# A change to a kernel

A Trainium2 kernel in Tile for eight cores. Each change is traced through the code before it is run; then its result is given, and at the end why.

## The inputs

From the reference program:

~~~python
kernel_name = 'mk_adj_ffn_d1_adj_r2_82391d'
~~~

The reference program's inputs, by name, type and shape, before any split over the cores:

~~~text
x: bfloat16 [3327, 256]
adj: bfloat16 [3327, 3327]
L0_gnn_weight: bfloat16 [256, 256]
L0_gnn_bias: bfloat16 [256]
L0_ffn_gate_w: bfloat16 [8, 256]
L0_ffn_w1: bfloat16 [8, 768, 256]
L0_ffn_w3: bfloat16 [8, 768, 256]
L0_ffn_w2: bfloat16 [8, 256, 768]
L0_ffn_sw1: bfloat16 [1536, 256]
L0_ffn_sw3: bfloat16 [1536, 256]
L0_ffn_sw2: bfloat16 [256, 1536]
~~~

## The kernel

This version passes the check below.

~~~python
import contextlib
from concourse import bass, mybir
from concourse.libnrt import PhysicalAddress, get_dma_mask_from_physical, physical_to_logical_core_id
BF = mybir.dt.bfloat16
F32 = mybir.dt.float32
ACT = mybir.ActivationFunctionType
OP = mybir.AluOpType
AX = mybir.AxisListType
ENG = mybir.EngineType
NODE = 128
N = 3327
D = 256
NT = 26
ROWS = 416
TP = 104
NJ = 4
HR = 208
E = 8
CAP = 128
EPS = 1e-5
def input_shard_spec():
    ex = (("core_a", "core_b", "hbm"), None, None)
    return {
        "L0_ffn_w1": ex,
        "L0_ffn_w3": ex,
        "L0_ffn_w2": ex,
        "L0_ffn_sw1": (("core_b", "hbm"), "core_a"),
        "L0_ffn_sw3": (("core_b", "hbm"), "core_a"),
        "L0_ffn_sw2": ("core_a", ("core_b", "hbm")),
    }
def kernel(tc, ins, outs):
    nc = tc.nc
    groups = [list(range(8))]
    x, adj, out = ins["x"], ins["adj"], outs[0]
    with contextlib.ExitStack() as st_, contextlib.ExitStack() as st_g, contextlib.ExitStack() as st_c:
        cst = st_.enter_context(tc.sbuf_pool(name="const", bufs=1))
        wp = st_.enter_context(tc.sbuf_pool(name="wts", bufs=1))
        wk = st_.enter_context(tc.sbuf_pool(name="work", bufs=1))
        pp = st_.enter_context(tc.psum_pool(name="ps", bufs=1))
        gk = st_g.enter_context(tc.sbuf_pool(name="gnn", bufs=1))
        st_.enter_context(tc.manual_schedule())
        def bank(shape, dt=F32, nm="ps"):
            return pp.tile(shape, dt, name=nm, tag="ps", bufs=6)
        def bank2(shape, dt=F32, nm="acc"):
            return pp.tile(shape, dt, name=nm, tag="acc", bufs=2)
        xt = gk.tile([128, NT, D], BF, name="xt")
        an = gk.tile([TP, NJ, N], BF, name="an")
        w1r = gk.tile([128, 6, D], BF, name="w1r")
        w3r = gk.tile([128, 6, D], BF, name="w3r")
        w2r = wk.tile([128, 2, 768], BF, name="w2r")
        s1r = gk.tile([128, 3, 128], BF, name="s1r")
        s3r = gk.tile([128, 3, 128], BF, name="s3r")
        s2r = gk.tile([128, 384], BF, name="s2r")
        xo = wk.tile([TP, NJ, D], BF, name="xo")
        gw = cst.tile([E, D], BF, name="gw")
        wg = cst.tile([128, 2, D], BF, name="wg")
        bg = cst.tile([TP, D], BF, name="bg")
        ln_chunks = [(g, min(g + 4, NT)) for g in range(0, NT, 4)]
        def load_x(eng, a, b):
            eng.dma_start(out=xt[:, a:b, :], in_=x[a * 128:b * 128, :].rearrange("(t p) d -> p t d", p=128))
        load_x(nc.scalar, 0, 4)
        load_x(nc.scalar, 4, 8)
        pid = nc.sync.partition_id()
        start = nc.s_assert_within(pid * ROWS - pid // 7, 0, N - ROWS, skip_runtime_bounds_check_because="the core index is in range(8)")
        arows = adj[bass.ds(start, ROWS), :].rearrange("(j p) k -> p j k", p=TP)
        def load_adj(h, a, b):
            nc.sync.dma_start(out=an[:, 2 * h:2 * h + 2, a:b], in_=arows[:, 2 * h:2 * h + 2, a:b])
        load_adj(0, 0, 1024)
        load_x(nc.sync, 8, 14)
        load_adj(0, 1024, 2048)
        load_x(nc.sync, 14, 20)
        load_adj(0, 2048, N)
        load_x(nc.sync, 20, 25)
        nc.sync.dma_start(out=s1r[:], in_=ins["L0_ffn_sw1"].rearrange("(p j) d -> p j d", j=3))
        nc.sync.dma_start(out=s3r[:], in_=ins["L0_ffn_sw3"].rearrange("(p j) d -> p j d", j=3))
        nc.sync.dma_start(out=s2r[:], in_=ins["L0_ffn_sw2"][:, :])
        load_adj(1, 0, 1664)
        load_adj(1, 1664, N)
        nc.sync.dma_start(out=xo[:], in_=x[bass.ds(start, ROWS), :].rearrange("(j p) d -> p j d", p=TP))
        nc.sync.dma_start(out=w1r[:], in_=ins["L0_ffn_w1"].rearrange("o (p j) d -> p (o j) d", j=6))
        nc.sync.dma_start(out=w3r[:], in_=ins["L0_ffn_w3"].rearrange("o (p j) d -> p (o j) d", j=6))
        nc.sync.dma_start(out=w2r[:], in_=ins["L0_ffn_w2"].rearrange("o (k p) h -> p (o k) h", p=128))
        ident = cst.tile([128, 128], BF, name="ident")
        nc.gpsimd.memset(ident[:], 1.0)
        nc.gpsimd.affine_select(out=ident[:], in_=ident[:], compare_op=OP.is_equal, fill=0.0, base=0, pattern=[[-1, 128]], channel_multiplier=1)
        nc.gpsimd.dma_start(out=xt[:127, 25, :], in_=x[25 * 128:N, :])
        nc.gpsimd.dma_start(out=wg[:], in_=ins["L0_gnn_weight"].rearrange("(k p) f -> p k f", p=128))
        nc.gpsimd.dma_start(out=bg[:], in_=ins["L0_gnn_bias"][:].unsqueeze(0).to_broadcast([TP, D]))
        nc.gpsimd.dma_start(out=gw[:], in_=ins["L0_ffn_gate_w"][:, :])
        warm = bank([128, 8, 128], BF, "warm")
        for i in range(44):
            nc.tensor.transpose(warm[:, i % 8, :], ident[:], ident[:])
        ones = cst.tile([TP, TP], BF, name="ones")
        nc.gpsimd.memset(ones[:], 1.0)
        tri = cst.tile([TP, TP], BF, name="tri")
        nc.gpsimd.affine_select(out=tri[:], in_=ones[:], compare_op=OP.is_gt, fill=0.0, base=0, pattern=[[1, TP]], channel_multiplier=-1)
        slotb = cst.tile([TP, CAP], BF, name="slotb")
        nc.gpsimd.iota(slotb[:], pattern=[[1, CAP]], base=1, channel_multiplier=0, allow_small_or_imprecise_dtypes=True)
        io8 = cst.tile([TP, E], F32, name="io8")
        nc.gpsimd.iota(io8[:], pattern=[[1, E]], base=0, channel_multiplier=0, allow_small_or_imprecise_dtypes=True)
        tkb = cst.tile([128, ROWS], BF, name="tkb")
        nc.gpsimd.iota(tkb[:], pattern=[[1, ROWS]], base=-2 * TP, channel_multiplier=0, allow_small_or_imprecise_dtypes=True)
        wr = wk.tile([TP, NJ, E, 2], BF, name="wr")
        nc.gpsimd.iota(wr[:, :, :, 1], pattern=[[TP, NJ], [0, E]], base=-2 * TP, channel_multiplier=1, allow_small_or_imprecise_dtypes=True)
        epsc = cst.tile([128, 1], F32, name="epsc")
        nc.vector.memset(epsc[:], EPS)
        mvx = wk.tile([128, NT, 2], F32, name="mvx")
        nc.vector.memset(mvx[:, 25, :], 1.0)
        swT = wp.tile([128, 9, 128], BF, name="swT")
        exT = wp.tile([128, 36, 128], BF, name="exT")
        shw = wp.tile([128, 8, 9, 128], BF, name="shw")
        exA = [wp.tile([128, 8, 12, 128], BF, name=f"exA{i}") for i in range(2)]
        exB = wp.tile([128, 8, 12, 128], BF, name="exB")
        cc = st_c.enter_context(tc.collective(replica_groups=groups, shared_outs=[shw[:], exA[0][:], exA[1][:], exB[:]], sems=4))
        def exchange(i, dst, src):
            inc = cc.remote_dma_broadcast_einops(
                dst.rearrange("p r b f -> p r (b f)"), src.rearrange("p b f -> p (b f)"),
                remote_sem=cc.sems[i], repeat="R p f -> S p R f")
            cc.wait_inc(cc.sems[i], inc, acquire=[dst[:]])
        stx = wk.tile([128, NT, 6], F32, name="stx")
        rsx = wk.tile([128, NT], F32, name="rsx")
        nbx = wk.tile([128, NT], F32, name="nbx")
        kp = [128] * 25 + [127]
        how = ["papp", "papp", "papp", "papp", "papp", "pavv", "va"]
        def ln_stats(t):
            nc.vector.bn_stats(stx[:kp[t], t, :], xt[:kp[t], t, :])
            if t:
                ln_aggr(t - 1)
        def ln_aggr(t):
            nc.vector.bn_aggr(mvx[:kp[t], t, :], stx[:kp[t], t, :])
        def ln_sqrt(c):
            a, b = ln_chunks[c]
            nc.scalar.activation(rsx[:, a:b], mvx[:, a:b, 1], ACT.Sqrt, bias=epsc[:])
        def ln_scale(c):
            a, b = ln_chunks[c]
            nc.vector.reciprocal(rsx[:, a:b], rsx[:, a:b])
            nc.vector.scalar_tensor_tensor(nbx[:, a:b], mvx[:, a:b, 0], -1.0, rsx[:, a:b], OP.mult, OP.mult)
        def ln_apply(c, which):
            a, b = ln_chunks[c]
            for t in range(a, b):
                w = how[c][t - a]
                if w not in which:
                    continue
                p = kp[t]
                v, r, n = xt[:p, t, :], rsx[:p, t:t + 1], nbx[:p, t:t + 1]
                if w == "p":
                    nc.gpsimd.tensor_scalar(v, v, r, n, OP.mult, OP.add)
                elif w == "a":
                    nc.scalar.activation(v, v, ACT.Identity, bias=n, scale=r)
                else:
                    nc.vector.tensor_scalar(v, v, r, n, OP.mult, OP.add)
        G = [list(range(g, min(g + 4, NT))) for g in range(0, NT, 4)]
        zp = [pp.tile([128, 2, HR], F32, name=f"z{h}", tag="acc", bufs=2) for h in range(2)]
        tps, aTs = {}, {}
        def four(tp, n=4):
            return tp.rearrange("p a b -> p (a b)")[:, :n * HR].rearrange("p (u i) -> p u i", u=n)
        def T(h, g):
            tps[h, g] = tv = four(bank([128, 8, 128], BF, "tp"))
            for u, t in enumerate(G[g]):
                for j in range(2):
                    nc.tensor.transpose(tv[:kp[t], u, j * TP:(j + 1) * TP], an[:, 2 * h + j, t * 128:t * 128 + kp[t]], ident[:TP, :TP])
        def V(h, g, cp=None):
            cp = cp or nc.scalar.copy
            tv = tps.pop((h, g))
            aTs[h, g] = aT = gk.tile([128, 4, HR], BF, name="aT", tag="aT", bufs=10)
            if G[g][-1] == 25:
                cp(aT[:, 0, :], tv[:, 0, :])
                cp(aT[:127, 1, :], tv[:127, 1, :])
            else:
                cp(aT[:], tv)
        def Z(h, g):
            aT = aTs.pop((h, g))
            for u, t in enumerate(G[g]):
                for k in range(2):
                    nc.tensor.matmul(zp[h][:, k, :], lhsT=xt[:kp[t], t, k * 128:(k + 1) * 128], rhs=aT[:kp[t], u, :], start=(t == 0 and k == 0), stop=(t == NT - 1), skip_group_check=True)
        def transposes(dst, srcs, cp, bank=bank):
            tp = bank([128, 8, 128], BF, "tp")
            for i, s in enumerate(srcs):
                nc.tensor.transpose(tp[:, i, :], s, ident[:])
            cp(dst, tp[:, :len(srcs), :])
        x1 = wk.tile([TP, NJ, D], F32, name="x1")
        x1n = wk.tile([TP, NJ, D], BF, name="x1n")
        xT = wk.tile([128, 2, ROWS], BF, name="xT")
        s2 = wk.tile([TP, NJ, 6], F32, name="s2")
        mv = wk.tile([TP, NJ, 2], F32, name="mv")
        rs = wk.tile([TP, NJ], F32, name="rs")
        lg = wk.tile([TP, NJ, E], F32, name="lg")
        zTs, gps = {}, {}
        def z_out(h):
            zTs[h] = zT = wk.tile([128, 2, HR], BF, name="zT", tag="zT", bufs=2)
            nc.vector.tensor_copy(zT[:], zp[h][:])
        def zw(h):
            zT = zTs[h]
            gps[h] = gp = bank([128, 2, D], F32, "gp")
            for u in range(2):
                for k in range(2):
                    nc.tensor.matmul(gp[:TP, u, :], lhsT=zT[:, k, u * TP:(u + 1) * TP], rhs=wg[:, k, :], start=(k == 0), stop=(k == 1))
        def x1_stats(h):
            js = (2 * h, 2 * h + 1)
            for j in js:
                nc.vector.tensor_tensor(x1[:, j, :], gps[h][:TP, j - 2 * h, :], x1[:, j, :], OP.add)
            for j in js:
                nc.vector.bn_stats(s2[:, j, :], x1[:, j, :])
            for j in js:
                nc.vector.bn_aggr(mv[:, j, :], s2[:, j, :])
        def x1_norm(h):
            js = slice(2 * h, 2 * h + 2)
            nc.scalar.activation(rs[:, js], mv[:, js, 1], ACT.Sqrt, bias=epsc[:TP, :])
            nc.vector.reciprocal(rs[:, js], rs[:, js])
            for j in (2 * h, 2 * h + 1):
                nc.vector.tensor_scalar(x1n[:, j, :], x1[:, j, :], mv[:, j, 0:1], rs[:, j:j + 1], OP.subtract, OP.mult)
        def x1_T(h):
            tv = four((bank2 if h else bank)([128, 8, 128], BF, "tp"), 2)
            for k in range(2):
                for j in range(2):
                    nc.tensor.transpose(tv[:, k, j * TP:(j + 1) * TP], x1n[:, 2 * h + j, k * 128:(k + 1) * 128], ident[:TP, :TP])
            nc.vector.tensor_copy(xT[:, :, h * HR:(h + 1) * HR], tv)
        def gate(h):
            lps = (bank2 if h else bank)([128, 512], F32, "lps")
            for j in (2 * h, 2 * h + 1):
                for k in range(2):
                    nc.tensor.matmul(lps[:TP, j * E:(j + 1) * E], lhsT=xT[:, k, j * TP:(j + 1) * TP], rhs=gT[:, k, :], start=(k == 0), stop=(k == 1))
            js = slice(2 * h, 2 * h + 2)
            nc.vector.tensor_copy(lg[:, js, :], lps[:TP, 2 * h * E:(2 * h + 2) * E].rearrange("p (j e) -> p j e", j=2))
        mx = wk.tile([TP, NJ, 8], F32, name="mx")
        ix = wk.tile([TP, NJ, 8], mybir.dt.uint32, name="ix")
        def top2(h):
            for j in (2 * h, 2 * h + 1):
                nc.vector.max(mx[:, j, :], lg[:, j, :])
                nc.vector.max_index(ix[:, j, :], mx[:, j, :], lg[:, j, :])
        src = [w[:, hh * 3 + c, k * 128:(k + 1) * 128] for hh in range(2) for w in (w1r, w3r) for c in range(3) for k in range(2)]
        src += [w2r[:, k, j::6] for j in range(6) for k in range(2)]
        def own_T(g, cp=None):
            transposes(exT[:, 8 * g:min(8 * g + 8, 36), :], src[8 * g:8 * g + 8], cp or nc.scalar.copy, bank2)
            if g == 1:
                exchange(1, exA[0], exT[:, 0:12, :])
            elif g == 2:
                exchange(2, exA[1], exT[:, 12:24, :])
            elif g == 4:
                exchange(3, exB, exT[:, 24:36, :])
        def stats(a, b):
            for t in range(a, b):
                ln_stats(t)
        vcp = nc.vector.tensor_copy
        stats(0, 7)
        ln_sqrt(0)
        ln_scale(0)
        T(0, 0); T(0, 1)
        V(0, 0)
        ln_apply(0, "pa")
        stats(7, 11)
        ln_sqrt(1)
        V(0, 1)
        Z(0, 0)
        ln_scale(1)
        ln_apply(1, "pa")
        T(0, 2); T(0, 3)
        V(0, 2)
        Z(0, 1)
        stats(11, 15)
        ln_sqrt(2)
        ln_scale(2)
        ln_apply(2, "pa")
        V(0, 3)
        T(0, 4); T(0, 5)
        Z(0, 2)
        stats(15, 19)
        ln_sqrt(3)
        V(0, 4)
        ln_scale(3)
        ln_apply(3, "pa")
        T(0, 6)
        Z(0, 3)
        stats(19, 23)
        ln_sqrt(4)
        V(0, 5)
        ln_scale(4)
        ln_apply(4, "pa")
        stats(23, 26)
        ln_aggr(25)
        ln_sqrt(5)
        ln_sqrt(6)
        V(0, 6)
        ln_scale(5)
        ln_scale(6)
        ln_apply(5, "pav")
        ln_apply(6, "av")
        for j in range(NJ):
            nc.gpsimd.tensor_tensor(x1[:, j, :], xo[:, j, :], bg[:], OP.add)
        stp = [s1r[:, j, :] for j in range(3)] + [s3r[:, j, :] for j in range(3)] + [s2r[:, j::3] for j in range(3)]
        transposes(swT[:, 0:8, :], stp[0:8], vcp)
        tp = bank([128, 8, 128], BF, "tp")
        nc.tensor.transpose(tp[:, 0, :], stp[8], ident[:])
        gT = cst.tile([128, 2, E], BF, name="gT")
        for k in range(2):
            nc.tensor.transpose(tp[:, 1 + k, :E], gw[:, k * 128:(k + 1) * 128], ident[:E, :E])
        vcp(swT[:, 8, :], tp[:, 0, :])
        vcp(gT[:], tp[:, 1:3, :E])
        exchange(0, shw, swT)
        T(1, 0)
        V(1, 0)
        Z(0, 4)
        T(1, 1)
        V(1, 1, vcp)
        Z(0, 5)
        T(1, 2)
        V(1, 2)
        Z(0, 6)
        z_out(0)
        Z(1, 0)
        zw(0)
        x1_stats(0)
        T(1, 3)
        V(1, 3)
        Z(1, 1)
        T(1, 4)
        x1_norm(0)
        V(1, 4)
        Z(1, 2)
        T(1, 5); T(1, 6)
        V(1, 5); V(1, 6)
        Z(1, 3)
        x1_T(0)
        own_T(0)
        Z(1, 4)
        Z(1, 5)
        gate(0)
        top2(0)
        Z(1, 6)
        z_out(1)
        own_T(1)
        zw(1)
        x1_stats(1)
        own_T(2)
        x1_norm(1)
        st_g.close()
        fk = st_.enter_context(tc.sbuf_pool(name="ffn", bufs=1, reuse_waits="tile"))
        gsh = fk.tile([128, 12, ROWS], BF, name="gsh")
        hps = {}
        def shared_h(h, m):
            hs = slice(h * HR, (h + 1) * HR)
            hp = [bank([128, 2, HR], F32, f"h{v}") for v in range(2)]
            for v in range(2):
                for u in range(2):
                    q, jj = divmod(m + u, 3)
                    for k in range(2):
                        nc.tensor.matmul(hp[v][:, u, :], lhsT=shw[:, k * 4 + q, v * 3 + jj, :], rhs=xT[:, k, hs], start=(k == 0), stop=(k == 1))
            hps[h, m] = hp
        def shared_g(h, m):
            hs = slice(h * HR, (h + 1) * HR)
            hp = hps.pop((h, m))
            sl = fk.tile([128, 2, HR], BF, name="sl", tag="sl", bufs=3)
            nc.scalar.activation(sl[:], hp[0][:], ACT.Silu)
            nc.vector.tensor_tensor(gsh[:, m:m + 2, hs], sl[:], hp[1][:], OP.mult)
        def shared_both(h, m):
            shared_h(h, m)
            shared_g(h, m)
        ixf = wk.tile([TP, NJ, 2], F32, name="ixf")
        bc = lambda ap: ap.to_broadcast([TP, NJ, E])
        iob = io8[:].unsqueeze(1).to_broadcast([TP, NJ, E])
        mk = wk.tile([TP, NJ, E], F32, name="mk")
        m2 = wk.tile([TP, NJ, E], F32, name="m2")
        mb = wk.tile([TP, NJ, E], BF, name="mb")
        dl = wk.tile([TP, NJ, E], F32, name="dl")
        th = wk.tile([TP, NJ, E], F32, name="th")
        den = wk.tile([TP, NJ, E], F32, name="den")
        ex = wk.tile([TP, NJ, E], F32, name="ex")
        sm = wk.tile([TP, NJ, 1], F32, name="sm")
        pos = wk.tile([TP, NJ, E], F32, name="pos")
        pm = fk.tile([TP, NJ, E, CAP], BF, name="pm")
        def masks():
            nc.vector.tensor_copy(ixf[:], ix[:, :, 0:2])
            nc.vector.tensor_tensor(mk[:], iob, bc(ixf[:, :, 0:1]), OP.is_equal)
            nc.vector.tensor_tensor(m2[:], iob, bc(ixf[:, :, 1:2]), OP.is_equal)
            nc.vector.tensor_tensor(mk[:], mk[:], m2[:], OP.add)
            nc.vector.tensor_copy(mb[:], mk[:])
        def tanhs():
            nc.vector.tensor_tensor(dl[:], lg[:], bc(mx[:, :, 0:1]), OP.subtract)
            nc.scalar.activation(th[:], dl[:], ACT.Tanh, scale=0.5)
        def prefix():
            qps = bank([128, 512], F32, "qps")
            for j in range(NJ):
                for i in range(j + 1):
                    nc.tensor.matmul(qps[:TP, j * E:(j + 1) * E], lhsT=(tri if i == j else ones)[:], rhs=mb[:, i, :], start=(i == 0), stop=(i == j))
            nc.vector.scalar_tensor_tensor(pos[:], qps[:TP, :NJ * E].rearrange("p (j e) -> p j e", j=NJ), 1.0, mk[:], OP.add, OP.mult)
        def onehots(eng, es):
            for e in es:
                for j in range(NJ):
                    eng.tensor_scalar(pm[:, j, e, :], slotb[:], pos[:, j, e:e + 1], None, OP.is_equal)
        def scores():
            nc.vector.tensor_scalar(den[:], th[:], -1.0, 1.0, OP.mult, OP.add)
            nc.vector.reciprocal(den[:], den[:])
            nc.vector.scalar_tensor_tensor(ex[:], th[:], 1.0, den[:], OP.add, OP.mult)
            nc.vector.tensor_reduce(sm[:], ex[:], AX.X, OP.add)
            nc.vector.reciprocal(sm[:], sm[:])
            nc.vector.tensor_tensor(ex[:], ex[:], mk[:], OP.mult)
            nc.vector.tensor_tensor(wr[:, :, :, 0], ex[:], bc(sm[:]), OP.mult)
        shared_h(0, 0)
        shared_h(0, 2)
        shared_h(0, 4)
        x1_T(1)
        shared_g(0, 0)
        shared_h(0, 6)
        gate(1)
        shared_g(0, 2)
        top2(1)
        shared_h(0, 8)
        shared_g(0, 4)
        masks()
        shared_h(0, 10)
        shared_g(0, 6)
        shared_h(1, 0)
        prefix()
        shared_g(0, 8)
        tanhs()
        onehots(nc.gpsimd, (5, 6, 7))
        shared_h(1, 2)
        onehots(nc.vector, (0,))
        shared_g(0, 10)
        own_T(3)
        own_T(4)
        st_c.close()
        scores()
        shared_h(1, 4)
        shared_g(1, 0)
        for i, m in enumerate((6, 8, 10)):
            onehots(nc.vector, (1 + i,))
            shared_h(1, m)
            shared_g(1, m - 4)
        shared_g(1, 8)
        onehots(nc.vector, (4,))
        shared_g(1, 10)
        acc = [pp.tile([128, 2, D], F32, name=f"acc{i}", tag="acc", bufs=2) for i in range(2)]
        def shared_out(j):
            for m in range(12):
                q, jj = divmod(m, 3)
                nc.tensor.matmul(acc[j // 2][:TP, j % 2, :], lhsT=gsh[:, m, j * TP:(j + 1) * TP], rhs=shw[:, q::4, 6 + jj, :], start=(m == 0 and j % 2 == 0), stop=False, skip_group_check=True)
        xg = fk.tile([128, 2, E * CAP], BF, name="xg")
        pmf = pm.rearrange("p j e s -> p j (e s)")
        def gather(half):
            for k in range(2):
                xp = bank([128, 512], F32, "xp")
                for j in range(NJ):
                    nc.tensor.matmul(xp[:], lhsT=x1n[:, j, k * 128:(k + 1) * 128], rhs=pmf[:, j, half * 512:(half + 1) * 512], start=(j == 0), stop=(j == NJ - 1))
                (nc.vector.tensor_copy if k else nc.scalar.copy)(xg[:, k, half * 512:(half + 1) * 512], xp[:])
        shared_out(0)
        shared_out(2)
        gather(0)
        gather(1)
        wps = bank([128, E, 2], F32, "wps")
        for e in range(E):
            for j in range(NJ):
                nc.tensor.matmul(wps[:, e, :], lhsT=pm[:, j, e, :], rhs=wr[:, j, e, :], start=(j == 0), stop=(j == NJ - 1))
        ws = wk.tile([128, E, 2], F32, name="ws")
        nc.vector.tensor_copy(ws[:], wps[:])
        pt = fk.tile([128, E, ROWS], BF, name="pt")
        for e in range(E):
            nc.vector.tensor_scalar(pt[:, e, :], tkb[:], ws[:, e, 1:2], ws[:, e, 0:1], OP.is_equal, OP.mult)
        ge = fk.tile([128, E, 6, CAP], BF, name="ge")
        def expert_h(e, hh):
            hp = [bank([128, 3, CAP], F32, f"h{v}") for v in range(2)]
            for v in range(2):
                for c in range(3):
                    for k in range(2):
                        nc.tensor.matmul(hp[v][:, c, :], lhsT=exA[hh][:, e, v * 6 + c * 2 + k, :], rhs=xg[:, k, e * CAP:(e + 1) * CAP], start=(k == 0), stop=(k == 1))
            sl = fk.tile([128, 3, CAP], BF, name="sle", tag="sle", bufs=3)
            nc.scalar.activation(sl[:], hp[0][:], ACT.Silu)
            nc.vector.tensor_tensor(ge[:, e, hh * 3:hh * 3 + 3, :], sl[:], hp[1][:], OP.mult)
        ye = fk.tile([128, E, D], BF, name="ye")
        def expert_y(e):
            yp = bank([128, 512], F32, "yp")
            for c in range(6):
                nc.tensor.matmul(yp[:, :D], lhsT=ge[:, e, c, :], rhs=exB[:, e, 2 * c:2 * c + 2, :], start=(c == 0), stop=(c == 5))
            (nc.vector.tensor_copy if e % 2 else nc.scalar.copy)(ye[:, e, :], yp[:, :D])
        for e in range(E):
            expert_h(e, 0)
        for e in range(E):
            expert_h(e, 1)
            if e >= 6:
                expert_y(e - 6)
        for e in range(2, E):
            expert_y(e)
        om = fk.tile([TP, NJ, D], BF, name="om")
        every = fk.tile([TP, NJ, 8, D], BF, name="every")
        order = (0, 2, 1, 3)
        for j in order:
            if j % 2:
                shared_out(j)
            for e in range(E):
                nc.tensor.matmul(acc[j // 2][:TP, j % 2, :], lhsT=pt[:, e, j * TP:(j + 1) * TP], rhs=ye[:, e, :], start=False, stop=(e == E - 1), skip_group_check=True)
            nc.vector.tensor_tensor(om[:, j, :], acc[j // 2][:TP, j % 2, :], x1[:, j, :], OP.add)
        phys = {physical_to_logical_core_id(p, 0): p for p in range(NODE)}
        ob = out[0:7 * ROWS, :].rearrange("(r j p) d -> j p r d", p=TP, j=NJ)
        with tc.collective(replica_groups=groups, shared_outs=[every[:]], sems=NJ) as cc:
            for arm in tc.SwitchCoreId([ENG.Pool, ENG.SP, ENG.Activation], n=NODE):
                rank = arm.logical % 8
                root = phys[arm.logical - rank]
                if rank:
                    to = PhysicalAddress.from_phys(root, node_id=0)
                    mask = get_dma_mask_from_physical(int(arm), root)
                    for i, j in enumerate(order):
                        cc.remote_dma(every[:, j, rank, :], om[:, j, :], remote_sem=cc.sems[i], pid=to.pnc, routing_id=to.rid, dma_engine_mask=mask)
                else:
                    cc.wait_entry_barrier(synchronizes=[every[:]])
                    inc = sum(get_dma_mask_from_physical(phys[arm.logical + r], root).bit_count() for r in range(1, 8))
                    for i, j in enumerate(order):
                        cc.wait_inc(cc.sems[i], inc, acquire=[every[:, j, 1:8, :]])
                        nc.scalar.dma_start(out=ob[j, :, 0, :], in_=om[:, j, :])
                        nc.sync.dma_start(out=ob[j, :, 1:7, :], in_=every[:, j, 1:7, :])
                        b = 7 * ROWS - 1 + j * TP
                        z = 1 if j == 0 else 0
                        nc.scalar.dma_start(out=out[b + z:b + TP, :], in_=every[z:TP, j, 7, :])
~~~

## The check

Each version is built for the chip and then run in the instruction-level simulator with its race detector on. The run must end, and the outputs must be finite and agree with the reference within bounds. A version can fail by a data race, a semaphore race, a deadlock, NaN or inf, wrong values, a read of memory that it has not written, or a refusal by the build. The simulator fills memory that was never written with NaN and refuses most reads of bytes that still belong to an earlier tile. Tile gives a tile its slot at its first write; tiles of one tag take their slots in the order in which the code first writes them, while other ready work may be reordered; a deadlock over slots is found when the kernel is built.

## Change 1, to the kernel above

~~~diff
--- before.py
+++ after.py
@@ -1,5 +1,5 @@
 import contextlib
-from concourse import bass, mybir
+from concourse import bass, dve_ops, mybir
 from concourse.libnrt import PhysicalAddress, get_dma_mask_from_physical, physical_to_logical_core_id
 BF = mybir.dt.bfloat16
 F32 = mybir.dt.float32
@@ -16,8 +16,10 @@
 NJ = 4
 HR = 208
 E = 8
-CAP = 128
 EPS = 1e-5
+NK = 7
+SLOTS = 2 * ROWS
+BIG = 3.3895313892515355e38
 def input_shard_spec():
     ex = (("core_a", "core_b", "hbm"), None, None)
     return {
@@ -32,7 +34,7 @@
     nc = tc.nc
     groups = [list(range(8))]
     x, adj, out = ins["x"], ins["adj"], outs[0]
-    with contextlib.ExitStack() as st_, contextlib.ExitStack() as st_g, contextlib.ExitStack() as st_c:
+    with contextlib.ExitStack() as st_, contextlib.ExitStack() as st_g, contextlib.ExitStack() as st_c, contextlib.ExitStack() as st_f:
         cst = st_.enter_context(tc.sbuf_pool(name="const", bufs=1))
         wp = st_.enter_context(tc.sbuf_pool(name="wts", bufs=1))
         wk = st_.enter_context(tc.sbuf_pool(name="work", bufs=1))
@@ -40,9 +42,7 @@
         gk = st_g.enter_context(tc.sbuf_pool(name="gnn", bufs=1))
         st_.enter_context(tc.manual_schedule())
         def bank(shape, dt=F32, nm="ps"):
-            return pp.tile(shape, dt, name=nm, tag="ps", bufs=6)
-        def bank2(shape, dt=F32, nm="acc"):
-            return pp.tile(shape, dt, name=nm, tag="acc", bufs=2)
+            return pp.tile(shape, dt, name=nm, tag="ps", bufs=8)
         xt = gk.tile([128, NT, D], BF, name="xt")
         an = gk.tile([TP, NJ, N], BF, name="an")
         w1r = gk.tile([128, 6, D], BF, name="w1r")
@@ -94,14 +94,18 @@
         nc.gpsimd.memset(ones[:], 1.0)
         tri = cst.tile([TP, TP], BF, name="tri")
         nc.gpsimd.affine_select(out=tri[:], in_=ones[:], compare_op=OP.is_gt, fill=0.0, base=0, pattern=[[1, TP]], channel_multiplier=-1)
-        slotb = cst.tile([TP, CAP], BF, name="slotb")
-        nc.gpsimd.iota(slotb[:], pattern=[[1, CAP]], base=1, channel_multiplier=0, allow_small_or_imprecise_dtypes=True)
+        io128 = cst.tile([TP, 128], BF, name="io128")
+        nc.gpsimd.iota(io128[:], pattern=[[1, 128]], base=0, channel_multiplier=0, allow_small_or_imprecise_dtypes=True)
+        io7 = cst.tile([TP, 2 * NJ, NK], F32, name="io7")
+        nc.gpsimd.iota(io7[:], pattern=[[0, 2 * NJ], [1, NK]], base=0, channel_multiplier=0, allow_small_or_imprecise_dtypes=True)
+        edge = cst.tile([TP, 2 * NJ, NK], F32, name="edge")
+        nc.gpsimd.iota(edge[:], pattern=[[0, 2 * NJ], [128, NK]], base=128, channel_multiplier=0, allow_small_or_imprecise_dtypes=True)
         io8 = cst.tile([TP, E], F32, name="io8")
         nc.gpsimd.iota(io8[:], pattern=[[1, E]], base=0, channel_multiplier=0, allow_small_or_imprecise_dtypes=True)
         tkb = cst.tile([128, ROWS], BF, name="tkb")
         nc.gpsimd.iota(tkb[:], pattern=[[1, ROWS]], base=-2 * TP, channel_multiplier=0, allow_small_or_imprecise_dtypes=True)
-        wr = wk.tile([TP, NJ, E, 2], BF, name="wr")
-        nc.gpsimd.iota(wr[:, :, :, 1], pattern=[[TP, NJ], [0, E]], base=-2 * TP, channel_multiplier=1, allow_small_or_imprecise_dtypes=True)
+        tokc = cst.tile([TP, 2, NJ], F32, name="tokc")
+        nc.gpsimd.iota(tokc[:], pattern=[[0, 2], [TP, NJ]], base=-2 * TP, channel_multiplier=1, allow_small_or_imprecise_dtypes=True)
         epsc = cst.tile([128, 1], F32, name="epsc")
         nc.vector.memset(epsc[:], EPS)
         mvx = wk.tile([128, NT, 2], F32, name="mvx")
@@ -150,7 +154,7 @@
                 else:
                     nc.vector.tensor_scalar(v, v, r, n, OP.mult, OP.add)
         G = [list(range(g, min(g + 4, NT))) for g in range(0, NT, 4)]
-        zp = [pp.tile([128, 2, HR], F32, name=f"z{h}", tag="acc", bufs=2) for h in range(2)]
+        zp = [bank([128, 2, HR], F32, f"z{h}") for h in range(2)]
         tps, aTs = {}, {}
         def four(tp, n=4):
             return tp.rearrange("p a b -> p (a b)")[:, :n * HR].rearrange("p (u i) -> p u i", u=n)
@@ -173,13 +177,14 @@
             for u, t in enumerate(G[g]):
                 for k in range(2):
                     nc.tensor.matmul(zp[h][:, k, :], lhsT=xt[:kp[t], t, k * 128:(k + 1) * 128], rhs=aT[:kp[t], u, :], start=(t == 0 and k == 0), stop=(t == NT - 1), skip_group_check=True)
-        def transposes(dst, srcs, cp, bank=bank):
+        def transposes(dst, srcs, cp):
             tp = bank([128, 8, 128], BF, "tp")
             for i, s in enumerate(srcs):
                 nc.tensor.transpose(tp[:, i, :], s, ident[:])
             cp(dst, tp[:, :len(srcs), :])
         x1 = wk.tile([TP, NJ, D], F32, name="x1")
-        x1n = wk.tile([TP, NJ, D], BF, name="x1n")
+        x1n = wk.tile([128, NJ, D], BF, name="x1n")
+        nc.gpsimd.memset(x1n[96:, :, :], 0.0)
         xT = wk.tile([128, 2, ROWS], BF, name="xT")
         s2 = wk.tile([TP, NJ, 6], F32, name="s2")
         mv = wk.tile([TP, NJ, 2], F32, name="mv")
@@ -208,15 +213,15 @@
             nc.scalar.activation(rs[:, js], mv[:, js, 1], ACT.Sqrt, bias=epsc[:TP, :])
             nc.vector.reciprocal(rs[:, js], rs[:, js])
             for j in (2 * h, 2 * h + 1):
-                nc.vector.tensor_scalar(x1n[:, j, :], x1[:, j, :], mv[:, j, 0:1], rs[:, j:j + 1], OP.subtract, OP.mult)
+                nc.vector.tensor_scalar(x1n[:TP, j, :], x1[:, j, :], mv[:, j, 0:1], rs[:, j:j + 1], OP.subtract, OP.mult)
         def x1_T(h):
-            tv = four((bank2 if h else bank)([128, 8, 128], BF, "tp"), 2)
+            tv = four(bank([128, 8, 128], BF, "tp"), 2)
             for k in range(2):
                 for j in range(2):
-                    nc.tensor.transpose(tv[:, k, j * TP:(j + 1) * TP], x1n[:, 2 * h + j, k * 128:(k + 1) * 128], ident[:TP, :TP])
+                    nc.tensor.transpose(tv[:, k, j * TP:(j + 1) * TP], x1n[:TP, 2 * h + j, k * 128:(k + 1) * 128], ident[:TP, :TP])
             nc.vector.tensor_copy(xT[:, :, h * HR:(h + 1) * HR], tv)
         def gate(h):
-            lps = (bank2 if h else bank)([128, 512], F32, "lps")
+            lps = bank([128, 512], F32, "lps")
             for j in (2 * h, 2 * h + 1):
                 for k in range(2):
                     nc.tensor.matmul(lps[:TP, j * E:(j + 1) * E], lhsT=xT[:, k, j * TP:(j + 1) * TP], rhs=gT[:, k, :], start=(k == 0), stop=(k == 1))
@@ -231,7 +236,7 @@
         src = [w[:, hh * 3 + c, k * 128:(k + 1) * 128] for hh in range(2) for w in (w1r, w3r) for c in range(3) for k in range(2)]
         src += [w2r[:, k, j::6] for j in range(6) for k in range(2)]
         def own_T(g, cp=None):
-            transposes(exT[:, 8 * g:min(8 * g + 8, 36), :], src[8 * g:8 * g + 8], cp or nc.scalar.copy, bank2)
+            transposes(exT[:, 8 * g:min(8 * g + 8, 36), :], src[8 * g:8 * g + 8], cp or nc.scalar.copy)
             if g == 1:
                 exchange(1, exA[0], exT[:, 0:12, :])
             elif g == 2:
@@ -317,18 +322,18 @@
         x1_norm(0)
         V(1, 4)
         Z(1, 2)
+        own_T(0)
         T(1, 5); T(1, 6)
         V(1, 5); V(1, 6)
         Z(1, 3)
         x1_T(0)
-        own_T(0)
         Z(1, 4)
         Z(1, 5)
+        own_T(1)
         gate(0)
         top2(0)
         Z(1, 6)
         z_out(1)
-        own_T(1)
         zw(1)
         x1_stats(1)
         own_T(2)
@@ -358,43 +363,122 @@
         ixf = wk.tile([TP, NJ, 2], F32, name="ixf")
         bc = lambda ap: ap.to_broadcast([TP, NJ, E])
         iob = io8[:].unsqueeze(1).to_broadcast([TP, NJ, E])
-        mk = wk.tile([TP, NJ, E], F32, name="mk")
+        m1 = wk.tile([TP, NJ, E], F32, name="m1")
+        c1 = wk.tile([TP, NJ, E], F32, name="c1")
+        s1 = wk.tile([TP, NJ, E], F32, name="s1")
+        s2_ = wk.tile([TP, NJ, E], F32, name="s2_")
+        sl2 = wk.tile([TP, 2, NJ], F32, name="sl2")
+        wc = wk.tile([TP, 2, NJ], F32, name="wc")
+        gek = wk.tile([TP, 2 * NJ, NK], F32, name="gek")
+        hi = wk.tile([TP, 2 * NJ], F32, name="hi")
+        lo = wk.tile([TP, 2 * NJ], F32, name="lo")
+        bt = wk.tile([TP, 2 * NJ, 2, NK], BF, name="bt")
+        tab = wk.tile([1, 2, E], mybir.dt.int32, name="tab")
+        ws = wk.tile([128, 2, NK], F32, name="ws")
         m2 = wk.tile([TP, NJ, E], F32, name="m2")
-        mb = wk.tile([TP, NJ, E], BF, name="mb")
+        mb = wk.tile([TP, NJ, 2, E], BF, name="mb")
+        c2 = wk.tile([TP, NJ, E], F32, name="c2")
         dl = wk.tile([TP, NJ, E], F32, name="dl")
         th = wk.tile([TP, NJ, E], F32, name="th")
         den = wk.tile([TP, NJ, E], F32, name="den")
         ex = wk.tile([TP, NJ, E], F32, name="ex")
         sm = wk.tile([TP, NJ, 1], F32, name="sm")
-        pos = wk.tile([TP, NJ, E], F32, name="pos")
-        pm = fk.tile([TP, NJ, E, CAP], BF, name="pm")
+        pos = wk.tile([128, NJ, E], F32, name="pos")
+        nc.gpsimd.memset(pos[96:, :, :], -1.0 - 2 * TP)
         def masks():
             nc.vector.tensor_copy(ixf[:], ix[:, :, 0:2])
-            nc.vector.tensor_tensor(mk[:], iob, bc(ixf[:, :, 0:1]), OP.is_equal)
+            nc.vector.tensor_tensor(m1[:], iob, bc(ixf[:, :, 0:1]), OP.is_equal)
             nc.vector.tensor_tensor(m2[:], iob, bc(ixf[:, :, 1:2]), OP.is_equal)
-            nc.vector.tensor_tensor(mk[:], mk[:], m2[:], OP.add)
-            nc.vector.tensor_copy(mb[:], mk[:])
+            nc.vector.tensor_tensor(mb[:, :, 0, :], m1[:], m2[:], OP.add)
+            nc.vector.tensor_tensor(c1[:], iob, bc(ixf[:, :, 0:1]), OP.is_gt)
+            nc.vector.tensor_tensor(c2[:], iob, bc(ixf[:, :, 1:2]), OP.is_gt)
+            nc.vector.tensor_tensor(mb[:, :, 1, :], c1[:], c2[:], OP.add)
+        def prefix():
+            qps = bank([128, 512], F32, "qps")
+            qr = qps[:TP, :NJ * E].rearrange("p (j e) -> p j e", j=NJ)
+            qs = qps[:TP, NJ * E:2 * NJ * E].rearrange("p (j e) -> p j e", j=NJ)
+            for j in range(NJ):
+                for i in range(j + 1):
+                    nc.tensor.matmul(qr[:, j, :], lhsT=(tri if i == j else ones)[:], rhs=mb[:, i, 0, :], start=(i == 0), stop=(i == j))
+            for j in range(NJ):
+                for i in range(j + 1):
+                    nc.tensor.matmul(qs[:, j, :], lhsT=(tri if i == j else ones)[:], rhs=mb[:, i, 0, :], start=(i == 0), stop=False)
+                for i in range(NJ):
+                    nc.tensor.matmul(qs[:, j, :], lhsT=ones[:], rhs=mb[:, i, 1, :], start=False, stop=(i == NJ - 1))
+            cps = qps[:1, 2 * NJ * E:2 * NJ * E + 2 * E]
+            for j in range(NJ):
+                nc.tensor.matmul(cps, lhsT=ones[:, 0:1], rhs=mb[:, j, :, :], start=(j == 0), stop=(j == NJ - 1))
+            nc.vector.tensor_scalar(tab[:, 0, :], cps[:, 0:E], 1.0, None, OP.max)
+            nc.vector.tensor_copy(tab[:, 1, :], cps[:, E:2 * E])
+            nc.vector.scalar_tensor_tensor(pos[:TP], qr, 1.0, mb[:, :, 0, :], OP.add, OP.mult)
+            nc.vector.tensor_scalar(pos[:TP], pos[:TP], -1.0 - 2 * TP, None, OP.add)
+            nc.vector.tensor_tensor(s1[:], m1[:], qs, OP.mult)
+            nc.vector.tensor_tensor(s2_[:], m2[:], qs, OP.mult)
+        def load_table():
+            skip = "counts of this core's tokens"
+            _, n = nc.values_load_multi_w_load_instructions(tab[:, 0, :], engines=[ENG.DVE, ENG.PE, ENG.Activation], min_val=1, max_val=ROWS, skip_runtime_bounds_check_because=skip)
+            _, st = nc.values_load_multi_w_load_instructions(tab[:, 1, :], engines=[ENG.DVE, ENG.Activation], min_val=0, max_val=SLOTS, skip_runtime_bounds_check_because=skip)
+            for eng in (nc.vector, nc.tensor, nc.scalar):
+                for e0 in (0, 4):
+                    eng.move_shape([eng.shape_register(e) for e in range(e0, e0 + 4)], [[(1, n[e])] for e in range(e0, e0 + 4)])
+            starts.extend(st)
+        starts = []
+        def dyn(eng, e, ap):
+            return ap.shape_from_register(eng.shape_register(e))
+        pms = {}
+        def onehots(eng, e):
+            pms[e] = pm = fk2.tile([128, NJ, ROWS], BF, name="pm", tag="pm", bufs=4)
+            cut = (lambda ap: ap) if eng is nc.gpsimd else (lambda ap: dyn(eng, e, ap))
+            for j in range(NJ):
+                eng.tensor_scalar(cut(pm[:, j, :]), cut(tkb[:]), pos[:, j, e:e + 1], None, OP.is_equal)
+        def gather(e):
+            pm = pms.pop(e)
+            for k in range(2):
+                xp = bank([128, 512], F32, "xp")
+                for j in range(NJ):
+                    nc.tensor.matmul(dyn(nc.tensor, e, xp[:, :ROWS]), lhsT=x1n[:, j, k * 128:(k + 1) * 128], rhs=dyn(nc.tensor, e, pm[:, j, :]), start=(j == 0), stop=(j == NJ - 1))
+                if k:
+                    nc.vector.tensor_copy(dyn(nc.vector, e, xg[:, k, e, :]), dyn(nc.vector, e, xp[:, :ROWS]))
+                else:
+                    nc.scalar.activation(dyn(nc.scalar, e, xg[:, k, e, :]), dyn(nc.scalar, e, xp[:, :ROWS]), ACT.Identity)
+        def slot_parts():
+            nc.vector.tensor_reduce(sl2[:, 0, :], s1[:], AX.X, OP.add)
+            nc.vector.tensor_reduce(sl2[:, 1, :], s2_[:], AX.X, OP.add)
+            sf = sl2.rearrange("p c j -> p (c j)")
+            nc.vector.tensor_tensor(gek[:], sf.unsqueeze(2).to_broadcast([TP, 2 * NJ, NK]), edge[:], OP.is_ge)
+            nc.vector.tensor_reduce(hi[:], gek[:], AX.X, OP.add)
+            nc.vector.scalar_tensor_tensor(lo[:], hi[:], -128.0, sf, OP.mult, OP.add)
+            nc.vector.tensor_tensor(gek[:], io7[:], hi[:].unsqueeze(2).to_broadcast([TP, 2 * NJ, NK]), OP.is_equal)
+            nc.vector.tensor_tensor(bt[:, :, 0, :], gek[:], tokc.rearrange("p c j -> p (c j)").unsqueeze(2).to_broadcast([TP, 2 * NJ, NK]), OP.mult)
+            for i in range(2 * NJ):
+                nc.gpsimd.tensor_scalar(ah[:, i, :], io128[:], lo[:, i:i + 1], None, OP.is_equal)
         def tanhs():
             nc.vector.tensor_tensor(dl[:], lg[:], bc(mx[:, :, 0:1]), OP.subtract)
             nc.scalar.activation(th[:], dl[:], ACT.Tanh, scale=0.5)
-        def prefix():
-            qps = bank([128, 512], F32, "qps")
-            for j in range(NJ):
-                for i in range(j + 1):
-                    nc.tensor.matmul(qps[:TP, j * E:(j + 1) * E], lhsT=(tri if i == j else ones)[:], rhs=mb[:, i, :], start=(i == 0), stop=(i == j))
-            nc.vector.scalar_tensor_tensor(pos[:], qps[:TP, :NJ * E].rearrange("p (j e) -> p j e", j=NJ), 1.0, mk[:], OP.add, OP.mult)
-        def onehots(eng, es):
-            for e in es:
-                for j in range(NJ):
-                    eng.tensor_scalar(pm[:, j, e, :], slotb[:], pos[:, j, e:e + 1], None, OP.is_equal)
         def scores():
             nc.vector.tensor_scalar(den[:], th[:], -1.0, 1.0, OP.mult, OP.add)
             nc.vector.reciprocal(den[:], den[:])
             nc.vector.scalar_tensor_tensor(ex[:], th[:], 1.0, den[:], OP.add, OP.mult)
             nc.vector.tensor_reduce(sm[:], ex[:], AX.X, OP.add)
             nc.vector.reciprocal(sm[:], sm[:])
-            nc.vector.tensor_tensor(ex[:], ex[:], mk[:], OP.mult)
-            nc.vector.tensor_tensor(wr[:, :, :, 0], ex[:], bc(sm[:]), OP.mult)
+            nc.vector.tensor_tensor(s1[:], ex[:], m1[:], OP.mult)
+            nc.vector.tensor_tensor(s2_[:], ex[:], m2[:], OP.mult)
+            nc.vector.tensor_reduce(wc[:, 0, :], s1[:], AX.X, OP.add)
+            nc.vector.tensor_reduce(wc[:, 1, :], s2_[:], AX.X, OP.add)
+            for c in range(2):
+                nc.vector.tensor_tensor(wc[:, c, :], wc[:, c, :], sm.rearrange("p j o -> p (j o)"), OP.mult)
+            nc.vector.tensor_tensor(bt[:, :, 1, :], gek[:], wc.rearrange("p c j -> p (c j)").unsqueeze(2).to_broadcast([TP, 2 * NJ, NK]), OP.mult)
+        def slot_table():
+            wps = bank([128, 2, NK], F32, "wps")
+            for i in range(2 * NJ):
+                nc.tensor.matmul(wps[:], lhsT=ah[:, i, :], rhs=bt[:, i, :, :], start=(i == 0), stop=(i == 2 * NJ - 1))
+            nc.vector.tensor_copy(ws[:], wps[:])
+        def scatter(eng, kt):
+            eng.tensor_scalar(pt[:, kt, :], tkb[:], ws[:, 0, kt:kt + 1], ws[:, 1, kt:kt + 1], OP.is_equal, OP.mult)
+        pt = fk.tile([128, NK, ROWS], BF, name="pt")
+        fk2 = st_f.enter_context(tc.sbuf_pool(name="route", bufs=1, reuse_waits="tile"))
+        xg = fk2.tile([128, 2, E, ROWS], BF, name="xg")
+        ah = fk2.tile([TP, 2 * NJ, 128], BF, name="ah")
         shared_h(0, 0)
         shared_h(0, 2)
         shared_h(0, 4)
@@ -412,82 +496,110 @@
         shared_h(1, 0)
         prefix()
         shared_g(0, 8)
-        tanhs()
-        onehots(nc.gpsimd, (5, 6, 7))
+        onehots(nc.gpsimd, 3)
+        load_table()
+        onehots(nc.vector, 0)
         shared_h(1, 2)
-        onehots(nc.vector, (0,))
         shared_g(0, 10)
         own_T(3)
+        shared_g(1, 0)
+        onehots(nc.vector, 1)
+        shared_h(1, 4)
         own_T(4)
         st_c.close()
+        gather(0)
+        shared_g(1, 2)
+        onehots(nc.vector, 2)
+        shared_h(1, 6)
+        gather(1)
+        onehots(nc.gpsimd, 7)
+        shared_g(1, 4)
+        onehots(nc.vector, 4)
+        gather(2)
+        shared_h(1, 8)
+        gather(3)
+        shared_g(1, 6)
+        onehots(nc.vector, 5)
+        gather(4)
+        shared_h(1, 10)
+        shared_g(1, 8)
+        onehots(nc.vector, 6)
+        gather(5)
+        shared_g(1, 10)
+        gather(6)
+        tanhs()
+        gather(7)
+        slot_parts()
         scores()
-        shared_h(1, 4)
-        shared_g(1, 0)
-        for i, m in enumerate((6, 8, 10)):
-            onehots(nc.vector, (1 + i,))
-            shared_h(1, m)
-            shared_g(1, m - 4)
-        shared_g(1, 8)
-        onehots(nc.vector, (4,))
-        shared_g(1, 10)
-        acc = [pp.tile([128, 2, D], F32, name=f"acc{i}", tag="acc", bufs=2) for i in range(2)]
+        acc = [bank([128, 2, D], F32, f"acc{i}") for i in range(2)]
+        yps = [bank([128, 512], F32, f"yp{i}") for i in range(2)]
+        for i in range(2):
+            nc.tensor.matmul(yps[i][:, :ROWS], lhsT=ident[:], rhs=xT[:, i, :], start=True, stop=True)
         def shared_out(j):
             for m in range(12):
                 q, jj = divmod(m, 3)
                 nc.tensor.matmul(acc[j // 2][:TP, j % 2, :], lhsT=gsh[:, m, j * TP:(j + 1) * TP], rhs=shw[:, q::4, 6 + jj, :], start=(m == 0 and j % 2 == 0), stop=False, skip_group_check=True)
-        xg = fk.tile([128, 2, E * CAP], BF, name="xg")
-        pmf = pm.rearrange("p j e s -> p j (e s)")
-        def gather(half):
-            for k in range(2):
-                xp = bank([128, 512], F32, "xp")
-                for j in range(NJ):
-                    nc.tensor.matmul(xp[:], lhsT=x1n[:, j, k * 128:(k + 1) * 128], rhs=pmf[:, j, half * 512:(half + 1) * 512], start=(j == 0), stop=(j == NJ - 1))
-                (nc.vector.tensor_copy if k else nc.scalar.copy)(xg[:, k, half * 512:(half + 1) * 512], xp[:])
+        ges = {}
+        def expert_h(e):
+            ges[e] = ge = fk.tile([128, 6, ROWS], BF, name="ge", tag="ge", bufs=3)
+            for c in range(6):
+                hp = [bank([128, 512], F32, f"h{v}") for v in range(2)]
+                for v in range(2):
+                    for k in range(2):
+                        nc.tensor.matmul(dyn(nc.tensor, e, hp[v][:, :ROWS]), lhsT=exA[c // 3][:, e, v * 6 + (c % 3) * 2 + k, :], rhs=dyn(nc.tensor, e, xg[:, k, e, :]), start=(k == 0), stop=(k == 1))
+                sl = fk.tile([128, ROWS], BF, name="sle", tag="sle", bufs=3)
+                nc.scalar.activation(dyn(nc.scalar, e, sl[:]), dyn(nc.scalar, e, hp[0][:, :ROWS]), ACT.Silu)
+                nc.vector.custom_op(dve_ops.TENSOR_MUL_SAT, out=dyn(nc.vector, e, ge[:, c, :]), in0=dyn(nc.vector, e, sl[:]), in1=dyn(nc.vector, e, hp[1][:, :ROWS]), s0=BIG, s1=-BIG)
+        yt = [fk.tile([128, SLOTS + ROWS], BF, name=f"yt{i}") for i in range(2)]
+        ys = fk.tile([128, NK, D], BF, name="ys")
+        def expert_y(e):
+            ge = ges.pop(e)
+            for i in range(2):
+                yp = yps[i]
+                for c in range(6):
+                    nc.tensor.matmul(dyn(nc.tensor, e, yp[:, :ROWS]), lhsT=exB[:, e, 2 * c + i, :], rhs=dyn(nc.tensor, e, ge[:, c, :]), start=(c == 0), stop=(c == 5))
+                dst = yt[i][:, bass.ds(starts[e], ROWS)]
+                if i:
+                    nc.vector.tensor_copy(dst, yp[:, :ROWS])
+                else:
+                    nc.scalar.copy(dst, yp[:, :ROWS])
+        def slots_T(k0, k1, cp):
+            tp = bank([128, 4, D], BF, "tp")
+            for kt in range(k0, k1):
+                n = min(128, SLOTS - kt * 128)
+                for i in range(2):
+                    nc.tensor.transpose(tp[:n, kt - k0, i * 128:(i + 1) * 128], yt[i][:, kt * 128:kt * 128 + n], ident[:])
+            if k1 == NK:
+                cp(ys[:, k0:k1 - 1, :], tp[:, :k1 - 1 - k0, :])
+                cp(ys[:n, k1 - 1, :], tp[:n, k1 - 1 - k0, :])
+            else:
+                cp(ys[:, k0:k1, :], tp[:, :k1 - k0, :])
         shared_out(0)
+        slot_table()
         shared_out(2)
-        gather(0)
-        gather(1)
-        wps = bank([128, E, 2], F32, "wps")
+        for kt in (0, 1):
+            scatter(nc.vector, kt)
         for e in range(E):
-            for j in range(NJ):
-                nc.tensor.matmul(wps[:, e, :], lhsT=pm[:, j, e, :], rhs=wr[:, j, e, :], start=(j == 0), stop=(j == NJ - 1))
-        ws = wk.tile([128, E, 2], F32, name="ws")
-        nc.vector.tensor_copy(ws[:], wps[:])
-        pt = fk.tile([128, E, ROWS], BF, name="pt")
-        for e in range(E):
-            nc.vector.tensor_scalar(pt[:, e, :], tkb[:], ws[:, e, 1:2], ws[:, e, 0:1], OP.is_equal, OP.mult)
-        ge = fk.tile([128, E, 6, CAP], BF, name="ge")
-        def expert_h(e, hh):
-            hp = [bank([128, 3, CAP], F32, f"h{v}") for v in range(2)]
-            for v in range(2):
-                for c in range(3):
-                    for k in range(2):
-                        nc.tensor.matmul(hp[v][:, c, :], lhsT=exA[hh][:, e, v * 6 + c * 2 + k, :], rhs=xg[:, k, e * CAP:(e + 1) * CAP], start=(k == 0), stop=(k == 1))
-            sl = fk.tile([128, 3, CAP], BF, name="sle", tag="sle", bufs=3)
-            nc.scalar.activation(sl[:], hp[0][:], ACT.Silu)
-            nc.vector.tensor_tensor(ge[:, e, hh * 3:hh * 3 + 3, :], sl[:], hp[1][:], OP.mult)
-        ye = fk.tile([128, E, D], BF, name="ye")
-        def expert_y(e):
-            yp = bank([128, 512], F32, "yp")
-            for c in range(6):
-                nc.tensor.matmul(yp[:, :D], lhsT=ge[:, e, c, :], rhs=exB[:, e, 2 * c:2 * c + 2, :], start=(c == 0), stop=(c == 5))
-            (nc.vector.tensor_copy if e % 2 else nc.scalar.copy)(ye[:, e, :], yp[:, :D])
-        for e in range(E):
-            expert_h(e, 0)
-        for e in range(E):
-            expert_h(e, 1)
-            if e >= 6:
-                expert_y(e - 6)
-        for e in range(2, E):
-            expert_y(e)
+            expert_h(e)
+            if e >= 2:
+                expert_y(e - 2)
+        for kt in range(2, NK):
+            scatter(nc.gpsimd, kt)
+        expert_y(6)
+        expert_y(7)
+        st_f.close()
+        shared_out(1)
+        slots_T(0, 4, nc.vector.tensor_copy)
+        slots_T(4, 7, nc.scalar.copy)
+        shared_out(3)
+        fk3 = st_.enter_context(tc.sbuf_pool(name="outs", bufs=1, reuse_waits="tile"))
         om = fk.tile([TP, NJ, D], BF, name="om")
-        every = fk.tile([TP, NJ, 8, D], BF, name="every")
+        every = fk3.tile([TP, NJ, 8, D], BF, name="every")
         order = (0, 2, 1, 3)
         for j in order:
-            if j % 2:
-                shared_out(j)
-            for e in range(E):
-                nc.tensor.matmul(acc[j // 2][:TP, j % 2, :], lhsT=pt[:, e, j * TP:(j + 1) * TP], rhs=ye[:, e, :], start=False, stop=(e == E - 1), skip_group_check=True)
+            for kt in range(NK):
+                n = min(128, SLOTS - kt * 128)
+                nc.tensor.matmul(acc[j // 2][:TP, j % 2, :], lhsT=pt[:n, kt, j * TP:(j + 1) * TP], rhs=ys[:n, kt, :], start=False, stop=(kt == NK - 1), skip_group_check=True)
             nc.vector.tensor_tensor(om[:, j, :], acc[j // 2][:TP, j % 2, :], x1[:, j, :], OP.add)
         phys = {physical_to_logical_core_id(p, 0): p for p in range(NODE)}
         ob = out[0:7 * ROWS, :].rearrange("(r j p) d -> j p r d", p=TP, j=NJ)
~~~

### Trace

1. The hunks, in order:
   - `CAP` goes; `NK = 7`, `SLOTS = 832`, `BIG` and `st_f` arrive.
   - `bank2` goes; tag "ps" has 8 slots, and `zp` uses it.
   - New constants are `io128`, `io7`, `edge`, `tokc`; `slotb` and `wr` go.
   - `x1n` and `pos` grow to 128 rows, with memsets from row 96.
   - `own_T(0)` and `own_T(1)` move earlier.
   - `masks`, `prefix`, `load_table`, `slot_parts`, `scores` are rebuilt; per-expert counts go to shape registers.
   - `pm` becomes a tag of 4 slots, `xg` has 416 columns per expert, and `ge` has 3 slots.
   - `yps` holds two PSUM tiles; `yt` is written at runtime offsets, transposed into `ys` and combined with `pt`.
   - `every` moves to pool `fk3`, over the space of `fk2`.

2. PSUM slots: can eight slots of one tag deadlock in code order?
   - GNN phase: `zp[0]` takes a slot at `Z(0, 0)` and is freed by `z_out(0)`, before `Z(1, 0)` writes `zp[1]`. The `tp` tiles live beside it number two or three.
   - FFN start: `shared_h(0, 0)`, `(0, 2)`, `(0, 4)` hold six, and the `tp` of `x1_T(1)` is the seventh. `shared_g(0, 0)` frees two before `shared_h(0, 6)`. With `qps` the count is again seven.
   - Middle: after `shared_g(1, 0)` and `shared_h(1, 4)` four are held; `own_T(4)` and a gather's `xp` fit.
   - Last: `yps` and `acc` hold four, `wps` comes and goes, and each `expert_h` pair takes two of the remaining four. Code order never exceeds eight.

3. `pm` slots: first writes are in the order 3, 0, 1, 2, 7, 4, 5, 6, and gathers run 0 to 7. The write of 7 follows `gather(1)`, and its slot comes from `gather(0)`. Expert 4 takes that of `gather(1)`, 5 follows `gather(2)`, 6 follows `gather(3)`; each release precedes the write. `ge` holds e-2, e-1, e until `expert_y(e - 2)`, exactly three.

4. SBUF bytes per partition.
   - Constants about 4.4 KB, `wp` 2304+9216+18432+49152+24576 = 103680, `wk` about 18.5 KB.
   - `fk`: 9984+2496+5824+14976+2496+4992+3584+2048 = 46400. `fk2`: 13312+2048+13312 = 28672.
   - The sum is near 201.7 thousand bytes, below the limit of about 208 KiB by about 11 KB. `every` needs 16384 and lies within the 28672 freed.

5. Routing values. `tri` is a strict prefix. For a member, `pos` becomes rank+1-1-208 = rank-208; for others, -209. `tkb` runs from -208 to 207, exact in bf16, so -209 never matches. Rows 104..127 of `pos` stay -209 from `pos[96:, :, :]`; rows 96..103 are overwritten afterwards by `pos[:TP]`. The matching `x1n` rows are zero, so K=128 gathers read no unwritten bytes.

6. Starts. `c1` is `iob > ix0`, so the column sums over all tokens count choices of lower experts: the start. `qs` adds the rank. Do the groups in `qps` destroy each other's bits? Each `qs[:, j, :]` group issues its own `start` and finishes before the next; `cps` comes last. The Trainium skill's PSUM page says `first_mm` clears bits and leaves data, so finished columns survive.

7. Slot table. Slots run 0..831. `edge` is 128..896, so `hi` is the floor of slot/128, at most 6, and `lo` is 0..127. `bt` carries the token and the weight; each slot has one contributor in `wps`. Slots 832..895 get weight 0. `gek` is overwritten with the equality before `scores` reads it, and `slot_parts` precedes `scores`, so reuse of `s1` and `s2_` on the vector queue is after their reductions.

8. Partial columns. Vector one-hots write n[e] columns, and the gather reads n[e]; the Pool variants write all 416. `xp`, `xg`, `hp`, `sl`, `ge` are each read with the same count n[e] they were written with. `tab[:, 0, :]` is at least 1, so no empty shape occurs; an expert with no token computes one zero column.

9. Does `expert_y` read unwritten PSUM? `nc.vector.tensor_copy(dst, yp[:, :ROWS])` reads all 416 columns while the matmul wrote n[e]. The added identity matmuls with `rhs=xT[:, i, :]` fill all 416 first, with finite values. A later `start` clears the bank's bits only, so the tail holds older finite data.

10. Does that tail corrupt `yt`? Expert e writes start..start+415. Expert e+1 begins at start+n[e] and overwrites the tail, in order on the same engine (index 0 scalar, 1 vector). After expert 7, columns 0..831 are valid. The largest end is 832+416 = 1248, the width of `yt`.

11. `slots_T(4, 7)`: the last kt has n = 64; `ys[:n, 6, :]` is copied for 64 rows and the combine uses `pt[:n]`, `ys[:n]`. No unwritten row is read. The `tp` tile is 4·256·2 = 2048 bytes, one bank.

12. `acc`: `shared_out(0)` starts the bank; `shared_out(1)` starts nothing and finds its disjoint columns' bits clear, so it overwrites there. `shared_out(2)` and `(3)` are alike in the other bank. Every shared sum precedes its expert terms.

13. Operand rules. `TENSOR_MUL_SAT` takes `sl` from SBUF and one PSUM input; the VectorE limit of one PSUM tensor input is kept. Pool ops (`ah`, scatter, one-hots) touch SBUF only. `cps` [1,16] against `rhs` [104,2,8] has 16 columns on both sides. The definitions of `custom_op`, `move_shape` and the load call are left out; ±BIG is a bf16-range clamp under the evident reading.

14. Reuse by `every`. Could a peer's data land on the root's live `xg`? `tc.collective` with `shared_outs=[every[:]]` lists that tile in the signal that allows remote writes, and with `reuse_waits="tile"` it waits for the users of the `fk2` tiles on its own bytes. Their last readers, `gather(7)`, `expert_h(7)` and `slot_table`, precede `fk3`.

15. Moved `own_T`: groups 0 to 2 use `w1r`/`w3r` before `st_g.close()`, and 3, 4 use `w2r` in `wk`. Exchange order stays 0, 1, 2, 3. The register loads wait on `tab`, whose matmuls in `prefix` come earlier on the tensor queue, so no cycle forms.

16. No fault was reached. The riskiest new access is the full-width copy of `yps` after partial matmuls; the identity matmuls before the expert loop close it. What remains open is the builder's treatment of runtime shapes and the custom operation. The forecast is that the version passes.

Verdict before the run: it passes the check (chance of passing: 77 in 100).

### Result

The version passed the check.

## Why change 1 passed

A near version read memory that it had not written, or went out of bounds:

~~~text
concourse.bass_interp.WorkerFailure: Worker process crashed during simulation: 1 (exit code 1)
Worker 1 raised RuntimeError: Attempt to read data for psum tensor yp_1400 (id: 111) accessed memory that's potentially conflicting with
- h0_792 (line 45, id: 37)
- tp_991 (line 45, id: 49)
- xp_1141 (line 45, 
~~~

From that version to this one:

~~~diff
--- before.py
+++ after.py
@@ -533,4 +533,7 @@
         scores()
         acc = [bank([128, 2, D], F32, f"acc{i}") for i in range(2)]
+        yps = [bank([128, 512], F32, f"yp{i}") for i in range(2)]
+        for i in range(2):
+            nc.tensor.matmul(yps[i][:, :ROWS], lhsT=ident[:], rhs=xT[:, i, :], start=True, stop=True)
         def shared_out(j):
             for m in range(12):
@@ -553,5 +556,5 @@
             ge = ges.pop(e)
             for i in range(2):
-                yp = bank([128, 512], F32, "yp")
+                yp = yps[i]
                 for c in range(6):
                     nc.tensor.matmul(dyn(nc.tensor, e, yp[:, :ROWS]), lhsT=exB[:, e, 2 * c + i, :], rhs=dyn(nc.tensor, e, ge[:, c, :]), start=(c == 0), stop=(c == 5))
~~~

The place most likely to break is `expert_y`. Its matmuls write only `dyn(nc.tensor, e, yp[:, :ROWS])`, n[e] columns, while `nc.vector.tensor_copy(dst, yp[:, :ROWS])` and `nc.scalar.copy` read all 416.

The near version took `yp = bank([128, 512], F32, "yp")` for each expert. Its message says that a read of `yp_1400` reached memory potentially conflicting with `h0_792`, `tp_991` and `xp_1141`: earlier users of its slot, whose bytes the short matmul had not replaced. The only reads of a tile named `yp` are those two copies; the message does not say which of them it was.

Here `yp = yps[i]` is one lasting tile per bank, and `rhs=xT[:, i, :], start=True, stop=True` fills all 416 columns before any expert. A later partial `start` clears bits and leaves data, as the Trainium skill's PSUM page states, so the tail is finite and belongs to the same tile.

The tail copied into `yt` is harmless: `starts[e]` grows by each expert's token count, the next expert's copy on the same engine overwrites it, and expert 7's copy ends at most at 832 + 416 = 1248, the width of `yt`. The deciding rule, that most reads of bytes that still belong to an earlier tile are refused, comes from the check's text and the message.

The trace in hindsight. The forecast was right. Step 9 decided it, naming both the full-width copy and the identity matmuls that cover it; step 10 closed the tail in `yt`. The slot, byte and shape counts of steps 2, 3, 4, 7, 11 and 13 recount as given, but for one: the `tp` tiles beside `zp` in step 2 number at most two in code order, not "two or three", which leaves its conclusion unchanged.

Step 10 is too broad in "Expert e+1 begins at start+n[e]": the loaded n[e] is at least 1, so after an expert with no token the next begins at start+0. Its conclusion stands, because the next copy then overwrites that column too.

Step 13 rested on left-out definitions of `custom_op`, `move_shape` and the load call, and step 14 on those of `reuse_waits` and `shared_outs`. The pass settles these for this build and simulator only; no chip run is shown.

To carry over. When a matmul's width comes from a register but its PSUM tile is read at full width, check that the same tile was first written over the whole width read, and that whatever the stale tail reaches is overwritten before use.
